# A change to a kernel

A Trainium2 kernel in Tile for eight cores. Each change is traced through the code before it is run; then its result is given, and at the end why.

## The inputs

From the reference program:

~~~python
kernel_name = 'mk_adaln_d1_jaxref_r8_efa4a6'
~~~

The reference program's inputs, by name, type and shape, before any split over the cores:

~~~text
L0_attn_x: bfloat16 [2, 1024, 256]
L0_attn_g_norm: bfloat16 [256]
L0_attn_Wq: bfloat16 [256, 2048]
L0_attn_Wkv: bfloat16 [256, 256]
L0_attn_Wout: bfloat16 [2048, 256]
L0_attn_g_out: bfloat16 [256]
L0_ffn_router_w: bfloat16 [8, 256]
L0_ffn_w1: bfloat16 [8, 352, 256]
L0_ffn_w2: bfloat16 [8, 256, 176]
L0_c: bfloat16 [2, 256]
L0_wmod: bfloat16 [256, 1536]
~~~

## The kernel

This version passes the check below.

~~~python
import concourse.tile as tile
import concourse.bass as bass
from concourse import mybir
from concourse.masks import make_identity
BF = mybir.dt.bfloat16
F16 = mybir.dt.float16
F32 = mybir.dt.float32
U32 = mybir.dt.uint32
AF = mybir.ActivationFunctionType
OP = mybir.AluOpType
AX = mybir.AxisListType
ET = mybir.EngineType
_ALL = ("core_a", "core_b", "hbm")
GROUPS = [list(range(8))]
def input_shard_spec():
    return {
        "L0_attn_x": (None, _ALL, None),
        "L0_ffn_w1": (_ALL, None, None),
        "L0_ffn_w2": (_ALL, None, None),
    }
def kernel(tc, ins, outs):
    nc = tc.nc
    from contextlib import ExitStack
    with ExitStack() as ctx:
        sb = ctx.enter_context(tc.sbuf_pool(name="sb", bufs=1))
        wk = ctx.enter_context(tc.sbuf_pool(name="wk", bufs=2))
        dram = ctx.enter_context(tc.tile_pool(name="dram", bufs=1, space=bass.MemoryType.DRAM))
        psS = ctx.enter_context(tc.psum_pool(name="psS", bufs=3))
        psO = ctx.enter_context(tc.psum_pool(name="psO", bufs=2))
        psM = ctx.enter_context(tc.psum_pool(name="psM", bufs=3))
        every = [sb.tile([128, 8, 258], F16, name=f"every{b}") for b in range(2)]
        W1 = sb.tile([128, 4, 1408], BF, name="W1")
        W2d = dram.tile([8, 2, 88, 256], BF, name="W2d")
        fall = [sb.tile([128, 8, 256], BF, name=f"fall{b}") for b in range(2)]
        cc = ctx.enter_context(tc.collective(
            replica_groups=GROUPS, sems=6,
            shared_outs=[every[0][:], every[1][:], W1[:], W2d[:], fall[0][:], fall[1][:]]))
        _body(tc, nc, ins, outs[0], sb, wk, psS, psO, psM, every, W1, W2d, fall, cc)
def _body(tc, nc, ins, out, sb, wk, psS, psO, psM, every, W1, W2d, fall, cc):
    from contextlib import ExitStack
    order = ExitStack()
    order.enter_context(tc.manual_schedule(engines={ET.PE, ET.Activation, ET.DVE, ET.Pool, ET.SP}))
    x_d, wmod_d, c_d = ins["L0_attn_x"], ins["L0_wmod"], ins["L0_c"]
    V, S, G, PE = nc.vector, nc.scalar, nc.gpsimd, nc.tensor
    def pm(shape, dt=F32, name="pm"):
        return psM.tile(shape, dt, tag="pm", name=name)
    def pS(shape, dt=F32, name="s"):
        return psS.tile(shape, dt, tag="s", name=name)
    def pO(shape, dt=F32, name="o"):
        return psO.tile(shape, dt, tag="o", name=name)
    x = sb.tile([128, 2, 256], BF, name="x")
    nc.sync.dma_start(out=x[:], in_=x_d.rearrange("b p c -> p b c"))
    cT = sb.tile([128, 2, 2], BF, name="cT")
    nc.scalar.dma_start(out=cT[:], in_=c_d.rearrange("b (k p) -> p b k", p=128))
    wm0 = sb.tile([128, 2, 512], BF, name="wm0")
    wmr = wmod_d.rearrange("(k p) n -> p k n", p=128)
    nc.sync.dma_start(out=wm0[:], in_=wmr[:, :, 0:512])
    gn = sb.tile([128, 2], BF, name="gn")
    nc.sync.dma_start(out=gn[:], in_=ins["L0_attn_g_norm"].rearrange("(k p) -> p k", p=128))
    wkv = sb.tile([128, 2, 256], BF, name="wkv")
    nc.sync.dma_start(out=wkv[:], in_=ins["L0_attn_Wkv"].rearrange("(k p) n -> p k n", p=128))
    wq = sb.tile([128, 2, 2048], BF, name="wq")
    wqr = ins["L0_attn_Wq"].rearrange("(k p) n -> p k n", p=128)
    for i in range(2):
        nc.sync.dma_start(out=wq[:, :, 1024 * i:1024 * i + 1024], in_=wqr[:, :, 1024 * i:1024 * i + 1024])
    w1o = sb.tile([88, 4, 256], BF, name="w1o")
    nc.sync.dma_start(out=w1o[:], in_=ins["L0_ffn_w1"][0].rearrange("(t p) c -> p t c", p=88))
    w2o = sb.tile([128, 2, 176], BF, name="w2o")
    nc.sync.dma_start(out=w2o[:], in_=ins["L0_ffn_w2"][0].rearrange("(t p) c -> p t c", p=128))
    rw8 = sb.tile([8, 256], BF, name="rw8")
    nc.sync.dma_start(out=rw8[:], in_=ins["L0_ffn_router_w"][:, :])
    gob = sb.tile([128, 256], BF, name="gob")
    nc.sync.dma_start(out=gob[:], in_=ins["L0_attn_g_out"][:].partition_broadcast(128))
    dz = sb.tile([128, 512], BF, name="dz")
    V.memset(dz[:], 0.0)
    mhalf = sb.tile([128, 4], F32, name="mhalf")
    V.memset(mhalf[:], -0.5)
    send = [sb.tile([128, 258], F16, name=f"send{b}") for b in range(2)]
    for b in range(2):
        V.memset(send[b][:, 256:258], 1.0)
    warm = sb.tile([128, 1], F32, name="warm")
    S.activation(out=warm[:], in_=dz[:, 0:1], func=AF.Tanh)
    idb = sb.tile([128, 128], BF, name="idb")
    make_identity(nc, idb[:])
    idh = sb.tile([128, 128], F16, name="idh")
    V.tensor_copy(idh[:], idb[:])
    iota8 = sb.tile([128, 8], F32, name="iota8")
    G.iota(iota8[:], [[1, 8]], base=0, channel_multiplier=0, allow_small_or_imprecise_dtypes=True)
    dps = pS([128, 512], name="dummy")
    def dummies(n, w=512):
        for _ in range(n):
            PE.matmul(dps[:, 0:w], dz[:, 0:128], dz[:, 0:w], start=True, stop=True)
    dummies(6)
    def stats(src, name):
        st = sb.tile([128, 6], F32, name="st_" + name)
        V.bn_stats(st[:], src)
        mv = sb.tile([128, 2], F32, name="mv_" + name)
        V.bn_aggr(mv[:], st[:])
        return mv
    def rsq(out_ap, src, eps):
        n = src.shape[-1]
        e = wk.tile([128, n], F32, name="rsq_e", bufs=6)
        V.tensor_scalar(e[:], src, eps, None, OP.add)
        G.tensor_tensor(out_ap, e[:], mhalf[:, 0:n], OP.pow)
    r1 = [sb.tile([128, 1], F32, name=f"r1_{b}") for b in range(2)]
    xc = [sb.tile([128, 256], F32, name=f"xc{b}") for b in range(2)]
    def x_stats(b):
        mv = stats(x[:, b, :], f"h1_{b}")
        rsq(r1[b][:], mv[:, 1:2], 1e-5)
        return mv
    mv = x_stats(0)
    th = sb.tile([128, 2, 2], F32, name="th")
    S.activation(out=th[:], in_=cT[:], func=AF.Tanh, scale=0.5)
    chc = sb.tile([128, 2, 2], F32, name="chc")
    V.tensor_scalar(chc[:], cT[:], 0.5, None, OP.mult)
    sc = sb.tile([128, 2, 2], F16, name="sc")
    V.scalar_tensor_tensor(sc[:], th[:], 1.0, chc[:], OP.add, OP.mult)
    V.tensor_scalar(xc[0][:], x[:, 0, :], mv[:, 0:1], None, OP.subtract)
    def mod_mm(dst, b, w, col):
        for k in range(2):
            PE.matmul(dst, sc[:, b, k:k + 1].to_broadcast([128, 128]), w[:, k, col:col + dst.shape[-1]],
                      start=(k == 0), stop=(k == 1))
    CA = [None, None]
    SA = [None, None]
    for b in range(2):
        al = pO if b == 0 else pS
        CA[b] = al([128, 256], name=f"ca{b}")
        mod_mm(CA[b][:], b, wm0, 256)
        SA[b] = al([128, 256], name=f"sa{b}")
        mod_mm(SA[b][:], b, wm0, 0)
    dummies(6, 256)
    xnT = [[sb.tile([128, 128], F16, name=f"xnT{b}{k}") for k in range(2)] for b in range(2)]
    epsk = [sb.tile([128, 1], F32, name=f"epsk{b}") for b in range(2)]
    epsq = [sb.tile([128, 1], F32, name=f"epsq{b}") for b in range(2)]
    r2 = [sb.tile([128, 1], F32, name=f"r2_{b}") for b in range(2)]
    z = [sb.tile([128, 256], F32, name=f"z{b}") for b in range(2)]
    hh = [sb.tile([128, 256], F32, name=f"h{b}") for b in range(2)]
    hs = [sb.tile([128, 1], F32, name=f"hs{b}") for b in range(2)]
    xn = [sb.tile([128, 256], F16, name=f"xn{b}") for b in range(2)]
    def z_op(b):
        V.scalar_tensor_tensor(z[b][:], CA[b][:], 1.0, xc[b][:], OP.add, OP.mult)
    def h_op(b):
        V.scalar_tensor_tensor(hh[b][:], z[b][:], r1[b][:], SA[b][:], OP.mult, OP.add, accum_out=hs[b][:])
    def hs_op(b):
        V.tensor_scalar(hs[b][:], hs[b][:], 1.0 / 256, None, OP.mult)
    def xn_op(b):
        V.tensor_scalar(xn[b][:], hh[b][:], hs[b][:], None, OP.subtract)
    gnf = sb.tile([128, 2], F32, name="gnf")
    def xnT_op(b):
        tp = [pm([128, 128], F16, name=f"xnT_ps{k}") for k in range(2)]
        for k in range(2):
            PE.transpose(tp[k][:], xn[b][:, k * 128:(k + 1) * 128], idh[:])
        S.activation(out=xnT[b][0][:], in_=tp[0][:], func=AF.Copy, scale=gnf[:, 0:1])
        V.tensor_scalar(xnT[b][1][:], tp[1][:], gnf[:, 1:2], None, OP.mult)
    def h_stats(b):
        mv = stats(hh[b][:], f"h2_{b}")
        rsq(r2[b][:], mv[:, 1:2], 1e-5)
        V.tensor_scalar(epsk[b][:], mv[:, 1:2], 1e-5, 6.25e-14, OP.add, OP.mult)
        V.tensor_scalar(epsq[b][:], mv[:, 1:2], 1e-5, 2.0 ** -12 * 1e-12, OP.add, OP.mult)
    KV = [None, None]
    RK = [sb.tile([128, 1], F32, name=f"rk{b}") for b in range(2)]
    ssk = [sb.tile([128, 1], F32, name=f"ssk{b}") for b in range(2)]
    kn = [sb.tile([128, 128], F16, name=f"kn{b}") for b in range(2)]
    def kv_mm(b):
        KV[b] = pm([128, 256], name="kv_ps")
        for k in range(2):
            PE.matmul(KV[b][:], xnT[b][k][:], wkv[:, k, :], start=(k == 0), stop=(k == 1))
        sqk = sb.tile([128, 128], F32, name=f"sqk{b}")
        S.activation(out=sqk[:], in_=KV[b][:, 0:128], func=AF.Square, scale=0.25, accum_out=ssk[b][:])
    def v_op(b):
        V.tensor_scalar(send[b][:, 128:256], KV[b][:, 128:256], r2[b][:], None, OP.mult)
    def kn_op(b):
        V.tensor_scalar(kn[b][:], KV[b][:, 0:128], RK[b][:], None, OP.mult)
    def kT_op(b):
        kt = pm([128, 128], F16, name="kT_ps")
        PE.transpose(kt[:], kn[b][:], idh[:])
        V.tensor_copy(send[b][:, 0:128], kt[:])
    def head_send(b):
        cc.remote_dma_broadcast_einops(every[b][:], send[b][:], remote_sem=cc.sems[b], repeat="R p f -> S p R f")
        cc.wait_inc(cc.sems[b], 16, acquire=[every[b][:]])
    qT = [[sb.tile([128, 4, 128], F16, name=f"qT{b}{j}") for j in range(4)] for b in range(2)]
    def q_mm(b, j, alloc):
        qp = alloc([128, 4, 128], name="q_ps")
        for k in range(2):
            PE.matmul(qp[:], xnT[b][k][:], wq[:, k, j * 512:(j + 1) * 512], start=(k == 0), stop=(k == 1))
        return qp
    def q_rest(b, j, qp):
        sq = wk.tile([128, 4, 128], F32, name="sq")
        S.activation(out=sq[:], in_=qp[:], func=AF.Square, scale=0.25)
        ss = wk.tile([128, 4], F32, name="ss", bufs=4)
        V.tensor_reduce(ss[:], sq[:], axis=AX.X, op=OP.add)
        r = wk.tile([128, 4], F32, name="rq", bufs=4)
        rsq(r[:], ss[:], epsq[b][:])
        yield
        yield
        yield
        yield
        qn = wk.tile([128, 4, 128], F16, name="qn", bufs=3)
        V.tensor_tensor(qn[:], qp[:], r[:].unsqueeze(2).to_broadcast([128, 4, 128]), OP.mult)
        yield
        yield
        tp = pm([128, 4, 128], F16, name="qT_ps")
        for h in range(4):
            PE.transpose(tp[:, h, :], qn[:, h, :], idh[:])
        yield
        V.tensor_copy(qT[b][j][:], tp[:])
        yield
    def q_chunk(b, j):
        qp = q_mm(b, j, pm)
        yield
        yield from q_rest(b, j, qp)
    def run(g, n=99):
        for _ in range(n):
            if next(g, 0) == 0:
                return
    st1 = sb.tile([128, 6], F32, name="st_h1_1")
    V.bn_stats(st1[:], x[:, 1, :])
    z_op(0)
    mv1 = sb.tile([128, 2], F32, name="mv_h1_1")
    V.bn_aggr(mv1[:], st1[:])
    h_op(0)
    rsq(r1[1][:], mv1[:, 1:2], 1e-5)
    V.tensor_copy(gnf[:], gn[:])
    hs_op(0)
    V.tensor_scalar(xc[1][:], x[:, 1, :], mv1[:, 0:1], None, OP.subtract)
    xn_op(0)
    z_op(1)
    xnT_op(0)
    h_stats(0)
    kv_mm(0)
    q0 = q_mm(0, 0, pO)
    ss = sb.tile([128, 4], F32, name="ss0")
    sq = sb.tile([128, 4, 128], F32, name="sq0")
    rq = sb.tile([128, 4], F32, name="rq0")
    qn = sb.tile([128, 4, 128], F16, name="qn0")
    for h in range(4):
        S.activation(out=sq[:, h, :], in_=q0[:, h, :], func=AF.Square, scale=0.25, accum_out=ss[:, h:h + 1])
    h_op(1)
    rsq(RK[0][:], ssk[0][:], epsk[0][:])
    v_op(0)
    rsq(rq[:, 0:2], ss[:, 0:2], epsq[0][:])
    kn_op(0)
    rsq(rq[:, 2:4], ss[:, 2:4], epsq[0][:])
    kT_op(0)
    head_send(0)
    q1 = q_mm(0, 1, pO)
    dummies(3, 256)
    for i in range(2):
        V.tensor_tensor(qn[:, 2 * i:2 * i + 2, :], q0[:, 2 * i:2 * i + 2, :],
                        rq[:, 2 * i:2 * i + 2].unsqueeze(2).to_broadcast([128, 2, 128]), OP.mult)
        qt0 = pm([128, 2, 128], F16, name="qT_ps")
        for h in range(2):
            PE.transpose(qt0[:, h, :], qn[:, 2 * i + h, :], idh[:])
        dummies(2, 256)
        V.tensor_copy(qT[0][0][:, 2 * i:2 * i + 2, :], qt0[:])
    hs_op(1)
    xn_op(1)
    dummies(4, 256)
    wm1 = sb.tile([128, 2, 1024], BF, name="wm1")
    V.memset(wm1[0:1, 0, 0:1], 0.0)
    nc.sync.dma_start(out=wm1[:], in_=wmr[:, :, 512:1536])
    order.close()
    order.enter_context(tc.manual_schedule(engines={ET.PE, ET.Pool}))
    def head_b():
        xnT_op(1)
        yield
        h_stats(1)
        yield
        kv_mm(1)
        rsq(RK[1][:], ssk[1][:], epsk[1][:])
        v_op(1)
        kn_op(1)
        yield
        yield
        yield
        yield
        yield
        kT_op(1)
        head_send(1)
        V.tensor_copy(wo[0:1, 0, 0:1], send[1][0:1, 0:1])
        nc.sync.dma_start(out=wo[:], in_=ins["L0_attn_Wout"].rearrange("(k p) n -> p k n", p=128))
        yield
    wo = sb.tile([128, 16, 256], BF, name="wo")
    w1t = sb.tile([128, 2, 352], BF, name="w1t")
    w2t = sb.tile([88, 2, 256], BF, name="w2t")
    W2 = sb.tile([128, 11, 256], BF, name="W2")
    esel = sb.tile([128, 1408], F16, name="esel")
    wpad = [sb.tile([128, 128], F16, name=f"wpad{b}") for b in range(2)]
    rwT = sb.tile([128, 2, 8], BF, name="rwT")
    def expert_prep():
        p1 = pm([128, 2, 352], BF, name="w1_ps")
        for k in range(2):
            for t in range(4):
                PE.transpose(p1[:, k, t * 88:(t + 1) * 88], w1o[:, t, k * 128:(k + 1) * 128], idb[0:88, 0:88])
        yield
        V.tensor_copy(w1t[:], p1[:])
        p2 = pm([88, 2, 256], BF, name="w2_ps")
        for t in range(2):
            for hh in range(2):
                PE.transpose(p2[:, t, hh * 128:(hh + 1) * 128], w2o[:, hh, t * 88:(t + 1) * 88], idb[:])
        yield
        V.tensor_copy(w2t[:], p2[:])
        rt = pm([128, 2, 8], BF, name="rw_ps")
        for k in range(2):
            PE.transpose(rt[:, k, :], rw8[:, k * 128:(k + 1) * 128], idb[0:8, 0:8])
        yield
        V.tensor_copy(rwT[:], rt[:])
        cc.remote_dma_broadcast_einops(
            W1[:].rearrange("p a (r i) -> p a r i", r=8), w1t[:].rearrange("p k (a i) -> p (k a) i", a=2),
            remote_sem=cc.sems[2], repeat="R p a i -> S p a R i")
        cc.remote_dma_broadcast_einops(
            W2d[:], w2t[:], remote_sem=cc.sems[3], repeat="R p t h -> S R t p h")
        cc.wait_inc(cc.sems[2], 16, acquire=[W1[:]])
        cc.wait_inc(cc.sems[3], 16, acquire=[W2d[:]])
        nc.sync.dma_start(out=W2[:], in_=W2d[:].rearrange("r t p h -> (r t p) h").rearrange("(m q) h -> q m h", q=128))
        yield
    def esel_prep():
        for b in range(2):
            G.memset(wpad[b][:], 0.0)
        G.memset(esel[:], 1.0)
        yield
        yield
        G.affine_select(out=esel[:], in_=esel[:], pattern=[[1, 1408]], compare_op=OP.is_ge, fill=0.0, base=0, channel_multiplier=-176)
        yield
        yield
        G.affine_select(out=esel[:], in_=esel[:], pattern=[[-1, 1408]], compare_op=OP.is_ge, fill=0.0, base=175, channel_multiplier=176)
        yield
    G1 = sb.tile([128, 2, 256], F32, name="G1")
    CB = sb.tile([128, 2, 256], F32, name="CB")
    SB = sb.tile([128, 2, 256], F32, name="SB")
    GB = sb.tile([128, 2, 256], F32, name="GB")
    def floor_sign(dst, src):
        u = wk.tile([128, 256], F32, name="fs_u")
        V.tensor_scalar(u[:], src, -0.25, 0.25, OP.max, OP.min)
        s = wk.tile([128, 256], F32, name="fs_s")
        V.tensor_scalar(s[:], src, 0.0, 0.5, OP.is_ge, OP.mult)
        yield
        V.tensor_tensor(u[:], src, u[:], OP.subtract)
        yield
        V.scalar_tensor_tensor(dst, s[:], -0.25, u[:], OP.add, OP.add)
        yield
    def mod_late(b):
        m = pm([128, 512], name="m1")
        mod_mm(m[:], b, wm1, 0)
        yield
        S.activation(out=SB[:, b, :], in_=m[:, 256:512], func=AF.Copy)
        yield from floor_sign(G1[:, b, :], m[:, 0:256])
        G.tensor_tensor(G1[:, b, :], G1[:, b, :], gob[:], OP.mult)
        m = pm([128, 512], name="m2")
        mod_mm(m[:], b, wm1, 512)
        yield
        S.activation(out=CB[:, b, :], in_=m[:, 0:256], func=AF.Copy, bias=1.0)
        yield from floor_sign(GB[:, b, :], m[:, 256:512])
    OT = [sb.tile([128, 16, 128], F16, name=f"OT{b}") for b in range(2)]
    Y = [None, None]
    def outproj(b, heads):
        for h in heads:
            PE.matmul(Y[b][:], OT[b][:, h, :], wo[:, h, :], start=(h == 0), stop=(h == 15))
    ON = [None]
    def group_norm(g, o):
        if g % 2 == 0:
            ON[0] = wk.tile([128, 4, 128], F16, name="on")
        i = 2 * (g % 2)
        rl = wk.tile([128, 2, 1], F32, name="rl")
        V.reciprocal(rl[:], o[:, :, 128:129])
        V.tensor_tensor(ON[0][:, i:i + 2, :], o[:, :, 0:128], rl[:].to_broadcast([128, 2, 128]), OP.mult)
    def group_post(b, g, on):
        yield
        yield
        tp = pm([128, 4, 128], F16, name="oT_ps")
        for h in range(4):
            PE.transpose(tp[:, h, :], on[:, h, :], idh[:])
        V.tensor_copy(OT[b][:, 2 * g - 2:2 * g + 2, :], tp[:])
        yield
    X1 = sb.tile([128, 2, 256], F32, name="X1")
    hT = [sb.tile([128, 2, 128], F16, name=f"hT{b}") for b in range(2)]
    wT = [sb.tile([128, 128], F16, name=f"wT{b}") for b in range(2)]
    def post_ln(b):
        y = Y[b]
        mv = stats(y[:], f"o1_{b}")
        r = sb.tile([128, 1], F32, name=f"ro1_{b}")
        rsq(r[:], mv[:, 1:2], 1e-5)
        t = wk.tile([128, 256], F32, name="t_o")
        V.scalar_tensor_tensor(t[:], y[:], mv[:, 0:1], G1[:, b, :], OP.subtract, OP.mult)
        yield
        yield
        V.scalar_tensor_tensor(X1[:, b, :], t[:], r[:], x[:, b, :], OP.mult, OP.add)
        mv2 = stats(X1[:, b, :], f"o2_{b}")
        rr = sb.tile([128, 1], F32, name=f"ro2_{b}")
        rsq(rr[:], mv2[:, 1:2], 1e-5)
        t2 = wk.tile([128, 256], F32, name="t_o2")
        V.scalar_tensor_tensor(t2[:], X1[:, b, :], mv2[:, 0:1], CB[:, b, :], OP.subtract, OP.mult)
        yield
        yield
        h = wk.tile([128, 256], F16, name="h_o")
        V.scalar_tensor_tensor(h[:], t2[:], rr[:], SB[:, b, :], OP.mult, OP.add)
        yield
        yield
        yield
        yield
        tp = pm([128, 2, 128], F16, name="hT_ps")
        for k in range(2):
            PE.transpose(tp[:, k, :], h[:, k * 128:(k + 1) * 128], idh[:])
        yield
        S.activation(out=hT[b][:], in_=tp[:], func=AF.Copy)
        yield
    def router(b):
        lp = pm([128, 8], name="lg_ps")
        for k in range(2):
            PE.matmul(lp[:], hT[b][:, k, :], rwT[:, k, :], start=(k == 0), stop=(k == 1))
        yield
        m8 = wk.tile([128, 8], F32, name="m8")
        i8 = wk.tile([128, 8], U32, name="i8")
        V.max_with_indices(m8[:], i8[:], lp[:])
        d = wk.tile([128, 1], F32, name="dlt")
        V.tensor_tensor(d[:], m8[:, 0:1], m8[:, 1:2], OP.subtract)
        i8f = wk.tile([128, 2], F32, name="i8f")
        V.tensor_copy(i8f[:], i8[:, 0:2])
        tt = wk.tile([128, 1], F32, name="tt")
        S.activation(out=tt[:], in_=d[:], func=AF.Tanh, scale=0.5)
        yield
        e1 = wk.tile([128, 8], F32, name="e1")
        V.tensor_scalar(e1[:], iota8[:], i8f[:, 0:1], 0.25, OP.is_equal, OP.mult)
        e2 = wk.tile([128, 8], F32, name="e2")
        V.tensor_scalar(e2[:], iota8[:], i8f[:, 1:2], 0.25, OP.is_equal, OP.mult)
        ed = wk.tile([128, 8], F32, name="ed")
        V.tensor_tensor(ed[:], e1[:], e2[:], OP.subtract)
        es = wk.tile([128, 8], F32, name="es")
        V.tensor_tensor(es[:], e1[:], e2[:], OP.add)
        V.scalar_tensor_tensor(wpad[b][:, 0:8], ed[:], tt[:], es[:], OP.mult, OP.add)
        yield
        wp = pm([128, 128], F16, name="wT_ps")
        PE.transpose(wp[:], wpad[b][:], idh[:])
        V.tensor_copy(wT[b][:], wp[:])
        yield
    act = [sb.tile([128, 11, 128], BF, name=f"act{b}") for b in range(2)]
    wr = sb.tile([128, 11, 128], BF, name="wr")
    def moe_a():
        for m0, n in CH:
            wp = pm([128, 4, 128], name="w_ps")
            for i in range(n):
                PE.matmul(wp[:, i, :], esel[:, (m0 + i) * 128:(m0 + i + 1) * 128], wT[0][:],
                          start=(i == 0), stop=(i == n - 1), skip_group_check=True)
            S.activation(out=wr[:, m0:m0 + n, :], in_=wp[:, 0:n, :], func=AF.Copy)
            for j0 in range(m0, m0 + n, 2):
                c = min(2, m0 + n - j0)
                gu = pm([128, 2, 2, 128], name="gu_ps")
                for a in range(2):
                    for i in range(c):
                        for k in range(2):
                            PE.matmul(gu[:, a, i, :], W1[:, 2 * k + a, (j0 + i) * 128:(j0 + i + 1) * 128], hT[0][:, k, :],
                                      start=(k == 0 and i == 0 and a == 0), stop=(k == 1 and i == c - 1 and a == 1),
                                      skip_group_check=True)
                yield
                t = wk.tile([128, 2, 128], F32, name="ta", bufs=3)
                S.activation(out=t[:, 0:c, :], in_=gu[:, 0, 0:c, :], func=AF.Tanh, scale=0.5)
                s1 = wk.tile([128, 2, 128], BF, name="sa_", bufs=3)
                V.scalar_tensor_tensor(s1[:, 0:c, :], t[:, 0:c, :], 1.0, gu[:, 0, 0:c, :], OP.add, OP.mult)
                yield
                u1 = wk.tile([128, 2, 128], BF, name="ua_", bufs=3)
                V.tensor_tensor(u1[:, 0:c, :], gu[:, 1, 0:c, :], wr[:, j0:j0 + c, :], OP.mult)
                V.tensor_tensor(act[0][:, j0:j0 + c, :], s1[:, 0:c, :], u1[:, 0:c, :], OP.mult)
    CH = [(0, 4), (4, 4), (8, 3)]
    def moe_gu(b, m0, n, alloc_g, alloc_u):
        gp = alloc_g([128, 4, 128], name="g_ps")
        up = alloc_u([128, 4, 128], name="u_ps")
        for a, dst in enumerate((gp, up)):
            for i in range(n):
                for k in range(2):
                    PE.matmul(dst[:, i, :], W1[:, 2 * k + a, (m0 + i) * 128:(m0 + i + 1) * 128], hT[b][:, k, :],
                              start=(k == 0 and i == 0), stop=(k == 1 and i == n - 1), skip_group_check=True)
        t = wk.tile([128, 4, 128], F32, name="mt", bufs=3)
        S.activation(out=t[:, 0:n, :], in_=gp[:, 0:n, :], func=AF.Tanh, scale=0.5)
        return gp, up, t
    def moe_s(m0, n, gp, up, t):
        ub = wk.tile([128, 4, 128], BF, name="ub", bufs=3)
        S.activation(out=ub[:, 0:n, :], in_=up[:, 0:n, :], func=AF.Copy)
        s1 = wk.tile([128, 4, 128], BF, name="s1", bufs=3)
        V.scalar_tensor_tensor(s1[:, 0:n, :], t[:, 0:n, :], 1.0, gp[:, 0:n, :], OP.add, OP.mult)
        m1 = wk.tile([128, 4, 128], BF, name="m1_", bufs=3)
        V.tensor_tensor(m1[:, 0:n, :], s1[:, 0:n, :], ub[:, 0:n, :], OP.mult)
        return m1
    def moe_w(b, m0, n, alloc):
        wp = alloc([128, 4, 128], name="w_ps")
        for i in range(n):
            PE.matmul(wp[:, i, :], esel[:, (m0 + i) * 128:(m0 + i + 1) * 128], wT[b][:],
                      start=(i == 0), stop=(i == n - 1), skip_group_check=True)
        return wp
    def down_mm(b, y2, m0, n):
        for m in range(m0, m0 + n):
            PE.matmul(y2[:], act[b][:, m, :], W2[:, m, :], start=(m == 0), stop=(m == 10))
    def fin_op(b, y2):
        t = wk.tile([128, 256], F32, name="t_f")
        V.tensor_tensor(t[:], y2[:], GB[:, b, :], OP.mult)
        fin = sb.tile([128, 256], BF, name=f"fin{b}")
        V.tensor_tensor(fin[:], t[:], X1[:, b, :], OP.add)
        cc.remote_dma_broadcast_einops(fall[b][:], fin[:], remote_sem=cc.sems[4 + b], repeat="R p f -> S p R f")
        cc.wait_inc(cc.sems[4 + b], 16, acquire=[fall[b][:]])
        nc.sync.dma_start(out=out[b].rearrange("(r p) c -> p r c", p=128), in_=fall[b][:])
    steps = [(b, g, j) for b in range(2) for g in range(8) for j in range(4)]
    N = len(steps)
    P = [None] * N
    def qk(i):
        b, g, j = steps[i]
        s = pS([128, 2, 2, 128], name="s")
        for u in range(2):
            PE.matmul(s[:, u, :, :], every[b][:, 2 * j + u, 0:128], qT[b][g // 2][:, 2 * (g % 2):2 * (g % 2) + 2, :],
                      start=(u == 0), stop=(u == 1), skip_group_check=True)
        p = wk.tile([128, 2, 2, 128], BF, name="p", bufs=4)
        S.activation(out=p[:], in_=s[:], func=AF.Exp)
        P[i] = p
    def chain(*gs):
        for g in gs:
            yield from g
    def post_a():
        Y[0] = pm([128, 256], name="y_ps0")
        for q in range(4):
            outproj(0, range(4 * q, 4 * q + 4))
            yield
        yield from post_ln(0)
        yield from router(0)
        yield from moe_a()
    q1r = q_rest(0, 1, q1)
    run(q1r, 2)
    starts = {
        0: [q1r, q_chunk(0, 2), head_b()],
        8: [q_chunk(0, 3)],
        10: [esel_prep()],
        14: [chain(expert_prep(), mod_late(0), mod_late(1))],
        16: [q_chunk(1, 0)],
        24: [q_chunk(1, 1)],
        32: [q_chunk(1, 2)],
        36: [post_a()],
        40: [q_chunk(1, 3)],
    }
    active = []
    qk(0)
    qk(1)
    o = None
    for i in range(N):
        b, g, j = steps[i]
        if i + 2 < N:
            qk(i + 2)
        if j == 0:
            o = pO([128, 2, 129], name="o")
        for u in range(2):
            for h in range(2):
                PE.matmul(o[:, h, :], P[i][:, u, h, :], every[b][:, 2 * j + u, 128:257],
                          start=(j == 0 and u == 0 and h == 0), stop=(j == 3 and u == 1 and h == 1),
                          skip_group_check=True)
        if j == 3:
            group_norm(g, o)
            if g % 2 == 1:
                active.insert(0, group_post(b, g, ON[0]))
        active += starts.get(i, [])
        for f in list(active):
            if next(f, 0) == 0:
                active.remove(f)
    pass
    last, *others = active
    for f in others:
        run(f)
    Y[1] = pm([128, 256], name="y_ps1")
    outproj(1, range(12))
    run(last)
    outproj(1, range(12, 16))
    y2 = pO([128, 256], name="y2_ps")
    ln = post_ln(1)
    run(ln, 1)
    down_mm(0, y2, 0, 11)
    run(ln, 2)
    fin_op(0, y2)
    dps2 = pO([128, 512], name="dummy2")
    for _ in range(8):
        PE.matmul(dps2[:], dz[:, 0:128], dz[:], start=True, stop=True)
    run(ln)
    rt = router(1)
    run(rt, 1)
    al = [(pS, pS), (pS, pO), (pO, pm)]
    gus = []
    for c, (m0, n) in enumerate(CH):
        if c == 2:
            run(rt, 2)
        gus.append(moe_gu(1, m0, n, *al[c]))
    run(rt)
    y2 = pm([128, 256], name="y2_ps")
    for c, (m0, n) in enumerate(CH):
        wp = moe_w(1, m0, n, pm)
        ms = moe_s(m0, n, *gus[c])
        wrb = wk.tile([128, 4, 128], BF, name="wrb", bufs=3)
        S.activation(out=wrb[:, 0:n, :], in_=wp[:, 0:n, :], func=AF.Copy)
        V.tensor_tensor(act[1][:, m0:m0 + n, :], ms[:, 0:n, :], wrb[:, 0:n, :], OP.mult)
    for m0, n in CH:
        down_mm(1, y2, m0, n)
    fin_op(1, y2)
    order.close()
~~~

## The check

Each version is built for the chip and then run in the instruction-level simulator with its race detector on. The run must end, and the outputs must be finite and agree with the reference within bounds. A version can fail by a data race, a semaphore race, a deadlock, NaN or inf, wrong values, a read of memory that it has not written, or a refusal by the build. The simulator fills memory that was never written with NaN and refuses most reads of bytes that still belong to an earlier tile. Tile gives a tile its slot at its first write; tiles of one tag take their slots in the order in which the code first writes them, while other ready work may be reordered; a deadlock over slots is found when the kernel is built. The race detector takes semaphore waits and drains, with what follows from them, as order. Queue order serves between TensorE's matmuls and transposes, except in the row-tile case below; on another engine it does not order a compute instruction's write after an earlier compute instruction's read, whatever the distance. It also counts as data races, when nothing orders them, two engines on one PSUM bank and 32-partition quadrant, reads included; two matmuls from different row tiles of one tiling mode into one bank and quadrant; and two Pool instructions in which different Q7 cores both read or both write the same 16 partitions, the cores being counted from each operand's start partition. A wait on an engine's compute instruction covers its earlier compute instructions. Most reads of SBUF or PSUM bytes last written under another tensor's name are refused, padding included.

## Change 1, to the kernel above

~~~diff
--- before.py
+++ after.py
@@ -187,11 +187,13 @@
     def q_rest(b, j, qp):
         sq = wk.tile([128, 4, 128], F32, name="sq")
         S.activation(out=sq[:], in_=qp[:], func=AF.Square, scale=0.25)
+        yield
+        yield
         ss = wk.tile([128, 4], F32, name="ss", bufs=4)
         V.tensor_reduce(ss[:], sq[:], axis=AX.X, op=OP.add)
+        yield
         r = wk.tile([128, 4], F32, name="rq", bufs=4)
         rsq(r[:], ss[:], epsq[b][:])
-        yield
         yield
         yield
         yield
@@ -252,30 +254,32 @@
         for h in range(2):
             PE.transpose(qt0[:, h, :], qn[:, 2 * i + h, :], idh[:])
         dummies(2, 256)
+        if i == 0:
+            hs_op(1)
         V.tensor_copy(qT[0][0][:, 2 * i:2 * i + 2, :], qt0[:])
-    hs_op(1)
     xn_op(1)
-    dummies(4, 256)
+    dummies(2, 256)
     wm1 = sb.tile([128, 2, 1024], BF, name="wm1")
     V.memset(wm1[0:1, 0, 0:1], 0.0)
     nc.sync.dma_start(out=wm1[:], in_=wmr[:, :, 512:1536])
-    order.close()
-    order.enter_context(tc.manual_schedule(engines={ET.PE, ET.Pool}))
     def head_b():
         xnT_op(1)
         yield
         h_stats(1)
         yield
         kv_mm(1)
+        yield
+        yield
         rsq(RK[1][:], ssk[1][:], epsk[1][:])
+        yield
         v_op(1)
+        yield
         kn_op(1)
         yield
-        yield
-        yield
-        yield
-        yield
-        kT_op(1)
+        kt = pm([128, 128], F16, name="kT_ps")
+        PE.transpose(kt[:], kn[1][:], idh[:])
+        yield
+        V.tensor_copy(send[1][:, 0:128], kt[:])
         head_send(1)
         V.tensor_copy(wo[0:1, 0, 0:1], send[1][0:1, 0:1])
         nc.sync.dma_start(out=wo[:], in_=ins["L0_attn_Wout"].rearrange("(k p) n -> p k n", p=128))
@@ -299,6 +303,7 @@
             for hh in range(2):
                 PE.transpose(p2[:, t, hh * 128:(hh + 1) * 128], w2o[:, hh, t * 88:(t + 1) * 88], idb[:])
         yield
+        yield
         V.tensor_copy(w2t[:], p2[:])
         rt = pm([128, 2, 8], BF, name="rw_ps")
         for k in range(2):
@@ -318,13 +323,19 @@
         for b in range(2):
             G.memset(wpad[b][:], 0.0)
         G.memset(esel[:], 1.0)
-        yield
-        yield
+        for _ in range(8):
+            yield
         G.affine_select(out=esel[:], in_=esel[:], pattern=[[1, 1408]], compare_op=OP.is_ge, fill=0.0, base=0, channel_multiplier=-176)
-        yield
-        yield
+        for _ in range(8):
+            yield
         G.affine_select(out=esel[:], in_=esel[:], pattern=[[-1, 1408]], compare_op=OP.is_ge, fill=0.0, base=175, channel_multiplier=176)
         yield
+    W2g = sb.tile([128, 11, 256], F16, name="W2g")
+    def w2_scale():
+        for m in range(11):
+            G.tensor_tensor(W2g[:, m, :], W2[:, m, :], GB[:, 1, :], OP.mult)
+            yield
+            yield
     G1 = sb.tile([128, 2, 256], F32, name="G1")
     CB = sb.tile([128, 2, 256], F32, name="CB")
     SB = sb.tile([128, 2, 256], F32, name="SB")
@@ -332,6 +343,7 @@
     def floor_sign(dst, src):
         u = wk.tile([128, 256], F32, name="fs_u")
         V.tensor_scalar(u[:], src, -0.25, 0.25, OP.max, OP.min)
+        yield
         s = wk.tile([128, 256], F32, name="fs_s")
         V.tensor_scalar(s[:], src, 0.0, 0.5, OP.is_ge, OP.mult)
         yield
@@ -345,7 +357,7 @@
         yield
         S.activation(out=SB[:, b, :], in_=m[:, 256:512], func=AF.Copy)
         yield from floor_sign(G1[:, b, :], m[:, 0:256])
-        G.tensor_tensor(G1[:, b, :], G1[:, b, :], gob[:], OP.mult)
+        V.tensor_tensor(G1[:, b, :], G1[:, b, :], gob[:], OP.mult)
         m = pm([128, 512], name="m2")
         mod_mm(m[:], b, wm1, 512)
         yield
@@ -356,21 +368,27 @@
     def outproj(b, heads):
         for h in heads:
             PE.matmul(Y[b][:], OT[b][:, h, :], wo[:, h, :], start=(h == 0), stop=(h == 15))
-    ON = [None]
-    def group_norm(g, o):
-        if g % 2 == 0:
-            ON[0] = wk.tile([128, 4, 128], F16, name="on")
+    def group_norm(g, o, on):
         i = 2 * (g % 2)
         rl = wk.tile([128, 2, 1], F32, name="rl")
         V.reciprocal(rl[:], o[:, :, 128:129])
-        V.tensor_tensor(ON[0][:, i:i + 2, :], o[:, :, 0:128], rl[:].to_broadcast([128, 2, 128]), OP.mult)
-    def group_post(b, g, on):
-        yield
-        yield
-        tp = pm([128, 4, 128], F16, name="oT_ps")
-        for h in range(4):
-            PE.transpose(tp[:, h, :], on[:, h, :], idh[:])
-        V.tensor_copy(OT[b][:, 2 * g - 2:2 * g + 2, :], tp[:])
+        V.tensor_tensor(on[:, i:i + 2, :], o[:, :, 0:128], rl[:].to_broadcast([128, 2, 128]), OP.mult)
+    def group_post(b, g, o, on):
+        yield
+        group_norm(g, o, on)
+        yield
+        if g % 2 == 0 and not (b == 1 and g == 6):
+            return
+        hs_ = range(4) if g != 7 or b == 0 else range(2, 4)
+        if b == 1 and g == 6:
+            hs_ = range(2)
+        yield
+        tp = pm([128, len(hs_), 128], F16, name="oT_ps")
+        for a, h in enumerate(hs_):
+            PE.transpose(tp[:, a, :], on[:, h, :], idh[:])
+        yield
+        h0 = 4 * (g // 2) + hs_[0]
+        V.tensor_copy(OT[b][:, h0:h0 + len(hs_), :], tp[:])
         yield
     X1 = sb.tile([128, 2, 256], F32, name="X1")
     hT = [sb.tile([128, 2, 128], F16, name=f"hT{b}") for b in range(2)]
@@ -396,13 +414,12 @@
         V.scalar_tensor_tensor(h[:], t2[:], rr[:], SB[:, b, :], OP.mult, OP.add)
         yield
         yield
-        yield
-        yield
-        tp = pm([128, 2, 128], F16, name="hT_ps")
-        for k in range(2):
-            PE.transpose(tp[:, k, :], h[:, k * 128:(k + 1) * 128], idh[:])
-        yield
-        S.activation(out=hT[b][:], in_=tp[:], func=AF.Copy)
+        tp = [pm([128, 128], F16, name=f"hT_ps{k}") for k in range(2)]
+        for k in range(2):
+            PE.transpose(tp[k][:], h[:, k * 128:(k + 1) * 128], idh[:])
+        S.activation(out=hT[b][:, 0, :], in_=tp[0][:], func=AF.Copy)
+        V.tensor_copy(hT[b][:, 1, :], tp[1][:])
+        yield
         yield
     def router(b):
         lp = pm([128, 8], name="lg_ps")
@@ -429,8 +446,10 @@
         V.tensor_tensor(es[:], e1[:], e2[:], OP.add)
         V.scalar_tensor_tensor(wpad[b][:, 0:8], ed[:], tt[:], es[:], OP.mult, OP.add)
         yield
+        yield
         wp = pm([128, 128], F16, name="wT_ps")
         PE.transpose(wp[:], wpad[b][:], idh[:])
+        yield
         V.tensor_copy(wT[b][:], wp[:])
         yield
     act = [sb.tile([128, 11, 128], BF, name=f"act{b}") for b in range(2)]
@@ -441,7 +460,6 @@
             for i in range(n):
                 PE.matmul(wp[:, i, :], esel[:, (m0 + i) * 128:(m0 + i + 1) * 128], wT[0][:],
                           start=(i == 0), stop=(i == n - 1), skip_group_check=True)
-            S.activation(out=wr[:, m0:m0 + n, :], in_=wp[:, 0:n, :], func=AF.Copy)
             for j0 in range(m0, m0 + n, 2):
                 c = min(2, m0 + n - j0)
                 gu = pm([128, 2, 2, 128], name="gu_ps")
@@ -452,13 +470,15 @@
                                       start=(k == 0 and i == 0 and a == 0), stop=(k == 1 and i == c - 1 and a == 1),
                                       skip_group_check=True)
                 yield
+                if j0 == m0:
+                    S.activation(out=wr[:, m0:m0 + n, :], in_=wp[:, 0:n, :], func=AF.Copy)
                 t = wk.tile([128, 2, 128], F32, name="ta", bufs=3)
                 S.activation(out=t[:, 0:c, :], in_=gu[:, 0, 0:c, :], func=AF.Tanh, scale=0.5)
-                s1 = wk.tile([128, 2, 128], BF, name="sa_", bufs=3)
-                V.scalar_tensor_tensor(s1[:, 0:c, :], t[:, 0:c, :], 1.0, gu[:, 0, 0:c, :], OP.add, OP.mult)
                 yield
                 u1 = wk.tile([128, 2, 128], BF, name="ua_", bufs=3)
                 V.tensor_tensor(u1[:, 0:c, :], gu[:, 1, 0:c, :], wr[:, j0:j0 + c, :], OP.mult)
+                s1 = wk.tile([128, 2, 128], BF, name="sa_", bufs=3)
+                V.scalar_tensor_tensor(s1[:, 0:c, :], t[:, 0:c, :], 1.0, gu[:, 0, 0:c, :], OP.add, OP.mult)
                 V.tensor_tensor(act[0][:, j0:j0 + c, :], s1[:, 0:c, :], u1[:, 0:c, :], OP.mult)
     CH = [(0, 4), (4, 4), (8, 3)]
     def moe_gu(b, m0, n, alloc_g, alloc_u):
@@ -487,13 +507,17 @@
                       start=(i == 0), stop=(i == n - 1), skip_group_check=True)
         return wp
     def down_mm(b, y2, m0, n):
+        w = W2g if b else W2
         for m in range(m0, m0 + n):
-            PE.matmul(y2[:], act[b][:, m, :], W2[:, m, :], start=(m == 0), stop=(m == 10))
+            PE.matmul(y2[:], act[b][:, m, :], w[:, m, :], start=(m == 0), stop=(m == 10))
     def fin_op(b, y2):
-        t = wk.tile([128, 256], F32, name="t_f")
-        V.tensor_tensor(t[:], y2[:], GB[:, b, :], OP.mult)
         fin = sb.tile([128, 256], BF, name=f"fin{b}")
-        V.tensor_tensor(fin[:], t[:], X1[:, b, :], OP.add)
+        if b:
+            V.tensor_tensor(fin[:], y2[:], X1[:, b, :], OP.add)
+        else:
+            t = wk.tile([128, 256], F32, name="t_f")
+            V.tensor_tensor(t[:], y2[:], GB[:, b, :], OP.mult)
+            V.tensor_tensor(fin[:], t[:], X1[:, b, :], OP.add)
         cc.remote_dma_broadcast_einops(fall[b][:], fin[:], remote_sem=cc.sems[4 + b], repeat="R p f -> S p R f")
         cc.wait_inc(cc.sems[4 + b], 16, acquire=[fall[b][:]])
         nc.sync.dma_start(out=out[b].rearrange("(r p) c -> p r c", p=128), in_=fall[b][:])
@@ -521,17 +545,18 @@
         yield from router(0)
         yield from moe_a()
     q1r = q_rest(0, 1, q1)
-    run(q1r, 2)
+    run(q1r, 4)
     starts = {
         0: [q1r, q_chunk(0, 2), head_b()],
+        6: [esel_prep()],
         8: [q_chunk(0, 3)],
-        10: [esel_prep()],
-        14: [chain(expert_prep(), mod_late(0), mod_late(1))],
+        13: [chain(expert_prep(), mod_late(0), mod_late(1))],
         16: [q_chunk(1, 0)],
         24: [q_chunk(1, 1)],
         32: [q_chunk(1, 2)],
         36: [post_a()],
         40: [q_chunk(1, 3)],
+        45: [w2_scale()],
     }
     active = []
     qk(0)
@@ -549,30 +574,30 @@
                           start=(j == 0 and u == 0 and h == 0), stop=(j == 3 and u == 1 and h == 1),
                           skip_group_check=True)
         if j == 3:
-            group_norm(g, o)
-            if g % 2 == 1:
-                active.insert(0, group_post(b, g, ON[0]))
+            if g % 2 == 0:
+                on = wk.tile([128, 4, 128], F16, name="on")
+            active.insert(0, group_post(b, g, o, on))
         active += starts.get(i, [])
         for f in list(active):
             if next(f, 0) == 0:
                 active.remove(f)
-    pass
     last, *others = active
+    run(last)
     for f in others:
         run(f)
-    Y[1] = pm([128, 256], name="y_ps1")
-    outproj(1, range(12))
-    run(last)
-    outproj(1, range(12, 16))
-    y2 = pO([128, 256], name="y2_ps")
+    Y[1] = pS([128, 256], name="y_ps1")
+    outproj(1, range(16))
+    y2a = pO([128, 256], name="y2_ps")
     ln = post_ln(1)
     run(ln, 1)
-    down_mm(0, y2, 0, 11)
+    down_mm(0, y2a, 0, 11)
+    dps2 = pS([128, 512], name="dummy2")
+    def dummies2(n):
+        for _ in range(n):
+            PE.matmul(dps2[:], dz[:, 0:128], dz[:], start=True, stop=True)
+    dummies2(6)
     run(ln, 2)
-    fin_op(0, y2)
-    dps2 = pO([128, 512], name="dummy2")
-    for _ in range(8):
-        PE.matmul(dps2[:], dz[:, 0:128], dz[:], start=True, stop=True)
+    fin_op(0, y2a)
     run(ln)
     rt = router(1)
     run(rt, 1)
@@ -580,17 +605,19 @@
     gus = []
     for c, (m0, n) in enumerate(CH):
         if c == 2:
-            run(rt, 2)
+            run(rt, 3)
         gus.append(moe_gu(1, m0, n, *al[c]))
     run(rt)
     y2 = pm([128, 256], name="y2_ps")
+    mss = []
+    wps = []
     for c, (m0, n) in enumerate(CH):
-        wp = moe_w(1, m0, n, pm)
-        ms = moe_s(m0, n, *gus[c])
+        mss.append(moe_s(m0, n, *gus[c]))
+        wps.append(moe_w(1, m0, n, pm if c == 0 else pS))
+    for c, (m0, n) in enumerate(CH):
         wrb = wk.tile([128, 4, 128], BF, name="wrb", bufs=3)
-        S.activation(out=wrb[:, 0:n, :], in_=wp[:, 0:n, :], func=AF.Copy)
-        V.tensor_tensor(act[1][:, m0:m0 + n, :], ms[:, 0:n, :], wrb[:, 0:n, :], OP.mult)
-    for m0, n in CH:
+        S.activation(out=wrb[:, 0:n, :], in_=wps[c][:, 0:n, :], func=AF.Copy)
+        V.tensor_tensor(act[1][:, m0:m0 + n, :], mss[c][:, 0:n, :], wrb[:, 0:n, :], OP.mult)
         down_mm(1, y2, m0, n)
     fin_op(1, y2)
     order.close()
~~~

### Trace

1. The hunks in order.
- `q_rest`: yields redistributed around the reduce and `rsq`. Touches `sq`, `ss`, `rq`, and the lifetime of `qp` in tag `pm`.
- Head: `hs_op(1)` moves into the first `qt0` round, before its copy, and there are fewer dummies. The `order.close()` and PE/Pool re-entry go, so Activation, DVE and SP also keep code order to the end.
- `head_b`: more yields, with `kT_op` written inline.
- `expert_prep`: one extra yield. `esel_prep`: 8 yields between selects.
- New `W2g` [128,11,256] F16 and `w2_scale` on Pool.
- `floor_sign`: one more yield. The `G1` product moves to DVE.
- `group_norm` moves into `group_post`, which takes `o` and `on`. The last pair is split per group.
- `hT` uses two `pm` tiles. `router` gets two yields. `moe_a` moves the `wr` copy and `s1`.
- `down_mm`/`fin_op`: batch 1 uses `W2g` and no `GB`.
- `starts`, the drain after the loop, and the tail pools `pS`, `pO`, `pm` change.

2. Is each `qT` copied before `qk` reads it? `run(q1r, 4)` stops after `rsq`. Step 0 and step 1 yield, step 2 writes `qn`, step 4 transposes, step 5 copies. `qk(8)` is written at step 6. A `q_chunk` copies at offset 10: starts 0, 8, 16, 24, 32, 40 give 10, 18, 26, 34, 42, 50. The readers are written at 14, 22, 30, 38, 46, 54. All copies come first.

3. `head_b` by step: 0 `xnT_op(1)`, 1 `h_stats`, 2 `kv_mm`, 4 `rsq`, 5 `v_op`, 6 `kn_op`, 7 transpose, 8 copy and `head_send(1)`. `xnT[1]` exists before `q_chunk(1, 0)` at 16, and the wait for `every[1]` precedes `qk(32)` at step 30. `hs_op(1)` follows `h_op(1)` and precedes `xn_op(1)`.

4. Does in-order issue on every engine plus three `pm` slots make a cycle? Live tiles follow.
- Step 0: chunk (0,2) `qp` and two `xnT_ps`, three; the latter are read at once.
- Step 4: `qp`, `kv_ps`, `qT_ps` of `q1r`, three.
- Step 10: chunk (0,3) `qp`, chunk (0,2) `qT_ps`, `oT_ps`, three.
- Step 17: chunk (1,0) `qp`, `rw_ps`, chunk (0,3) `qT_ps`, three.
- Step 18: `oT_ps` is third; the `qT_ps` copy then frees a slot for `m1`.

5. Step 26 is tighter. `mod_late(0)` wrote `m2` at 23 and reads it in the subtract at 26. Chunk (1,1) `qp` lives 24 to 31, and chunk (1,0) `qT_ps` is written at 25 and copied at 26. `group_post(0, 5)`, first in `active`, writes a fourth tile at 26. Its transposes wait for the DVE subtract or copy. Neither needs that tile, whose own copy is at 27, and both need only earlier PE work. So DVE advances and PE follows: a stall without a cycle.

6. Step 34 repeats the pattern: chunk (1,2) `qp`, `m2` of `mod_late(1)`, chunk (1,1) `qT_ps`, then `oT_ps`. The copy of `qT_ps` at 34 follows only the clamp of `m2`, whose matmuls were issued at 33. No cycle.

7. Later `pm`: `y_ps0` lives 36 to 40, where `t_o` reads it. At 46 chunk (1,3) `qp` plus two `hT_ps` make three, the latter read at once. At 50 `qT_ps` and `oT_ps` make two. At 58 `oT_ps`, `w_ps`, `gu_ps` make three once the older `gu_ps` is read. At 62 it is the same. Both `wr` and `gu` are read after their matmuls, and `wr` is copied at the chunk's first `j0`, before any `u1` reads it.

8. Can the late `group_norm` clash with `pO`'s two slots? `o` of group g is read one step after its last matmul, while the next `o` takes the other slot; the third arrives three steps later. At the start `q0` is read before the loop and `q1` at step 2, while the second `o` arrives at step 4. Two slots suffice.

9. Does `OT` get all heads? Odd g writes `h0 = 4*(g//2)`, four heads: 0, 4, 8, and 12 for batch 0. Batch 1: g=6 uses `range(2)`, `h0` 12, width 2; g=7 uses `range(2, 4)`, `h0` 14, width 2. The `on` tile is shared by the pair, and `o` and `on` are passed as arguments, so rebinding does no harm. Batch 0 g=7: norm 32, transposes 34, copy 35, and `post_a` begins at 36. For batch 1, g=6 copies at 63, and g=7 is `active[0]`, run before `outproj(1, range(16))`.

10. `w2_scale`: who writes its inputs? `expert_prep` takes 13 to 17, so the `W2` load is written at 17. `mod_late(0)` takes ten yields, 18 to 27, and `mod_late(1)` 28 to 37, so `GB[:, 1, :]` is written by 37. The generator starts at 45, and the remainder is run in `others` before the tail. Pool sees SBUF operands only, all starting at partition 0, so each core keeps its own 16 partitions. `GB` is the same on every partition, because `mod_mm` broadcasts `sc` over 128 columns. Hence act·(W2·GB) equals (act·W2)·GB, and `fin_op(1)` rightly drops the product. BF against F16 operands already occur in `P` and `every`. `W2g` adds 5632 bytes per partition, a small growth.

11. Does Pool or SP block on a remote core? The sends for sems 0 to 3 are issued before their waits, at the head, 8 and 17, in the same order on all cores; `W2` and `W2g` depend on nothing later. The printed lines do not show which engine holds `wait_inc`; the order is acyclic on either.

12. `esel_prep` from 6: selects at 14 and 22; first use at 54. The `wpad` memsets at 6 precede `router`.

13. Tail slots. `pS`: `y_ps1`, `dummy2`, chunk 0 g; chunk 0 u takes the slot of `y_ps1`, already read by `post_ln`, and chunk 1 g takes `dummy2`'s. `pO`: `y2a` is read by `fin_op(0)` before chunk 1 u and chunk 2 g need both slots. `pm`: chunk 2 u, `wT_ps` (copied), then `w_ps`, then `y2` at its first write: three. `wps[1]` and `wps[2]` take `pS` slots whose readers in `moe_s` came earlier. `m1_` has three buffers for three live `mss`.

14. Is any PSUM bank read by ScalarE and VectorE at once? `hT_ps0` and `hT_ps1` are separate tiles, hence separate banks. `gu_ps` is read by both, as `m1` is; the Trainium skill's PSUM page says such reads collide, and both pass through tile dependencies by bank, which order them.

15. Weighing: no certain fault was found. The riskiest access is the fourth `pm` tile at steps 26 and 34 under full code order. It closes on `V.tensor_tensor(u[:], src, u[:], OP.subtract)` and `V.tensor_copy(qT[b][j][:], tp[:])`, which need nothing behind the stalled transposes. The residual risk is a slot deadlock missed in the count. The forecast is a pass.

Verdict before the run: it passes the check (chance of passing: 82 in 100).

### Result

The version passed the check.

## Why change 1 passed

A near version read memory that it had not written, or went out of bounds:

~~~text
concourse.bass_interp.WorkerFailure: Worker process crashed during simulation: 1 (exit code 1), 2 (exit code 1), 3 (exit code 1), 4 (exit code 1), 5 (exit code 1), 6 (exit code 1), 7 (exit code 1), 8 (exit code 1)
Worker 1 raised RuntimeError: Attempt to read data for sbuf tensor qT01_231 (id: 65) accessed memory that's uninitialized
(The other workers' errors are in this exception's `raised`, and on stderr.)
~~~

From that version to this one:

~~~diff
--- before.py
+++ after.py
@@ -546,5 +546,5 @@
         yield from moe_a()
     q1r = q_rest(0, 1, q1)
-    run(q1r, 1)
+    run(q1r, 4)
     starts = {
         0: [q1r, q_chunk(0, 2), head_b()],
~~~

The build follows code order: `qT` must be written in the code before `qk` reads it, or the matmul reads bytes nobody wrote. That rule comes from the code and the message.

The tightest place is `qT[0][1]`. Its reader `qk(8)` is written at the top of loop step 6, before that step's generators run. Its writer is `q1r`, whose `V.tensor_copy(qT[b][j][:], tp[:])` comes after nine yields: two after the Square, one after the reduce, three after `rsq`, two after `qn`, one after the transposes. Four are used by `run(q1r, 4)`. Steps 0 to 4 use the other five, so the copy is written at step 5, one step before the reader.

The near version differs only in `run(q1r, 1)`. There the copy falls at step 8, two steps after `qk(8)`. Its message names `qT01_231`, which is `qT` with b=0 and j=1, as uninitialized. By the same count, 3 would put the copy at step 6, still after `qk(8)` (not run), so 4 is the least that works. Before the change five fewer-spread yields were left by `run(q1r, 2)`, giving the same step 5; the change added yields and raised the count to match.

On a chip. No chip run of this version is shown, and a pass in the simulator leaves that open.

The trace in hindsight. The forecast was right. Step 2 decided it: four calls end after `rsq`, step 5 copies, and `qk(8)` follows at step 6; the near run confirms that this was the tight place. Step 15 instead called the fourth `pm` tile the riskiest; that doubt is settled by the build.

One step is false. Step 8 says "the third arrives three steps later"; `pO` tiles come at steps 4g, so it arrives four steps after the next one, and the slot is still free by then. Step 11 left open which engine holds `wait_inc`: by default none does; later users of the acquired buffers wait.

To carry over. When yields are added to a generator that was advanced by a fixed count before a loop, recount the step at which its write is issued against the step at which the first reader is written.
